# A change to a kernel

A Trainium2 kernel in Tile. Each change is traced through the code before it is run; then its result is given, and at the end why.

## The inputs

The reference program's inputs, by name, type and shape:

~~~text
x: float32 [16, 1024, 128]
adj: int32 [16, 1024, 1024]
L0_gnn_W: float32 [128, 128]
L0_gnn_a: float32 [256, 1]
L1_gnn_W: float32 [8, 128, 16]
L1_gnn_a: float32 [8, 32, 1]
L2_gnn_rel_weights: float32 [8, 128, 128]
L2_gnn_self_w: float32 [128, 128]
L2_gnn_self_b: float32 [128]
L2_gnn_ln_gamma: float32 [128]
L2_gnn_ln_beta: float32 [128]
L3_gnn_W: float32 [4, 128, 32]
~~~

## The kernel

This version passes the check below. Parts that the changes do not touch are left out, as marked.

~~~python
import math
from contextlib import ExitStack
import concourse.bass as bass
import concourse.tile as tile
from concourse import bass_isa, mybir
from concourse._compat import with_exitstack
from concourse.masks import make_identity
F32 = mybir.dt.float32
BF16 = mybir.dt.bfloat16
I32 = mybir.dt.int32
AF = mybir.ActivationFunctionType
ALU = mybir.AluOpType
AX = mybir.AxisListType
PSUM = bass.MemoryType.PSUM
P = 128
HALF = 512
EPS = 1e-5
SLOPE = 0.2
DECAY = 0.1
EXP_ROOM = 60.0
FAR = 2.0**100
def natural(nodes):
    return nodes.rearrange("(k p) f -> p k f", p=P)
class Buf:
    def __init__(self, pool, name):
        self.pool, self.name = pool, name
        self.place = self.view = None
        self.used = 0.0
        self.left = 0
        self.parts = {}
    @property
    def t(self):
        return self.view(self.place.tile) if self.view else self.place.tile
class Place:
    def __init__(self, tile):
        self.tile = tile
        self.holder = None
        self.free = 0.0
class Step:
    def __init__(self, engine, us, due, emit, lag, mode):
        self.engine, self.us, self.due, self.emit, self.lag, self.mode = engine, us, due, emit, lag, mode
        self.waits = 0
        self.next = []
        self.bufs = []
        self.ready = 0.0
        self.done = False
class Plan:
    LAG = 0.2
    SLACK = 0.00
    SWITCH = 0.1
    SAME = 43.42
    WINDOW = {"DVE": 0.32, "ACT": 0.56, "POOL": 24.74, "SP": 1.21, "PE": 0.04}
    URGENT = 87.13
    AHEAD = 4322.0
    def __init__(self):
        self.steps = []
        self.places = {}
        self.users = {}
        self.turns = {}
        self.scarce = ()
    def pool(self, name, tiles):
        self.places[name] = [Place(t) for t in tiles]
    def lent(self, pool, tile):
        buf, place = Buf(pool, "lent"), Place(tile)
        buf.place, place.holder = place, buf
        self.places[pool].append(place)
        return buf
    def user(self, pool, due, bufs, makers):
        self.users.setdefault(pool, []).append((due, bufs, makers))
    def step(self, engine, us, due, emit, reads=(), writes=(), lag=None, holds=(), floor=0.0, mode="full"):
        s = Step(engine, us, due, emit, self.LAG if lag is None else lag, mode)
        s.ready = floor
        for buf in holds:
            s.bufs.append(buf)
            buf.left += 1
        follows = set()
        for keys, writing in ((reads, False), (writes, True)):
            for key in keys:
                buf, part = key if isinstance(key, tuple) else (key, None)
                if buf not in s.bufs:
                    s.bufs.append(buf)
                    buf.left += 1
                buf.parts.setdefault(part, [None, []])
                for p, (writer, readers) in buf.parts.items():
                    if part is None or p is None or p == part:
                        if writer:
                            follows.add(writer)
                        if writing:
                            follows.update(readers)
        for keys, writing in ((reads, False), (writes, True)):
            for key in keys:
                buf, part = key if isinstance(key, tuple) else (key, None)
                if writing:
                    for p in list(buf.parts):
                        if part is None or p == part:
                            buf.parts[p] = [s, []]
                else:
                    buf.parts[part][1].append(s)
        if engine in ("ACT", "DVE") and any(buf.pool in self.scarce for buf in s.bufs):
            s.due -= self.URGENT
        follows.discard(s)
        s.waits = len(follows)
        for f in follows:
            f.next.append(s)
        self.steps.append(s)
        return s
# ... lines 107 to 120 left out
    def run(self):
        now = {}
        mode = None
# ... lines 124 to 139 left out
        while left:
# ... lines 141 to 164 left out
            s.done = True
            if s.engine == "PE":
                s.us += self.SWITCH * (s.mode != mode)
                mode = s.mode
            end = now[s.engine] = t + s.us
            for buf in s.bufs:
                buf.used = max(buf.used, end + s.lag + self.SLACK)
                buf.left -= 1
                if not buf.left:
# ... lines 174 to 176 left out
            for n in s.next:
                n.ready = max(n.ready, end if n.engine == s.engine and s.lag <= self.LAG else end + s.lag + self.SLACK)
                n.waits -= 1
                if not n.waits:
# ... lines 181 to 202 left out
):
    nc = tc.nc
    B, N, F = x.shape
    NB = N // P
    HB = NB // 2
    H1, _, D1 = w1.shape
    H3, _, D3 = w3.shape
    assert F == P and N == 2 * HALF and NB == 8
    assert (H1, D1, H3, D3) == (8, 16, 4, 32) and w0.shape[1] == P and w2.shape[1:] == (P, P)
    G1 = 4
    S3 = 1.0 / math.sqrt(D3)
    SLOT = 2 * P
# ... lines 215 to 217 left out
    const = ctx.enter_context(tc.tile_pool(name="bconst", bufs=1))
    dram = ctx.enter_context(tc.tile_pool(name="bdram", bufs=1, space=bass.MemoryType.DRAM))
    psum = ctx.enter_context(tc.tile_pool(name="bpsum", bufs=1, space=PSUM))
    wks = [psum.tile([P, 2 * HALF], F32, name=f"wk{n}") for n in range(2)]
    acc1_both = psum.tile([P, 2 * HALF], F32, name="acc1")
    acc1s = [acc1_both[:, n * HALF : (n + 1) * HALF] for n in range(2)]
    acc3s = [psum.tile([P, HALF], F32, name=f"acc3_{n}") for n in range(2)]
    ident = const.tile([P, P], F32, name="b_ident")
    far = const.tile([P, P], BF16, name="far")
    eps = const.tile([P, 1], F32, name="b_eps")
    nc.gpsimd.memset(eps, EPS)
    ones = const.tile([P, D3], F32, name="ones")
    nc.vector.memset(ones, 1.0)
    neg_one = const.tile([P, 1], F32, name="neg_one")
    nc.gpsimd.memset(neg_one, -1.0)
    warm = const.tile([P, 1], F32, name="warm")
    nc.gpsimd.memset(warm, 0.0)
    squares = const.tile([P, B * NB * 2 - NB], F32, name="squares")
    degrees = const.tile([P, B * NB, 1], F32, name="degrees")
    LATER1 = 126.77
    LATER3 = -19.68
    LATERX = 258.97
    sbuf = ctx.enter_context(tc.tile_pool(name="bsbuf", bufs=1))
    plan = Plan()
    def places(pool, count, shape, dtype=F32):
        tiles = [sbuf.tile(shape, dtype, name=f"{pool}_{n}") for n in range(count)]
        plan.pool(pool, tiles)
        return tiles
    def little(pool, shape):
        if pool not in plan.places:
            places(pool, 2, shape)
        return Buf(pool, pool)
    def constant(name, shape):
        plan.pool(name, [const.tile(shape, F32, name=name)])
        buf = Buf(name, name)
        buf.cols = shape[1]
        return buf
    w0c = constant("w0c", [P, P + 3])
    w1c = constant("w1c", [P, P + 2 * H1])
    w2c = constant("w2c", [P, 2 * P])
    w3c = constant("w3c", [P, P])
    rows = {name: constant(f"b_{name}_bc", [P, P]) for name in ("gamma", "beta", "self_b")}
    identity, farther, heated, square_of = (Buf(name, name) for name in ("ident", "far", "warm", "square"))
    for buf, t in ((identity, ident), (farther, far), (heated, warm)):
        plan.pool(buf.name, [t])
    plan.pool("square", [dram.tile([P, P], F32, name="square")])
    plan.scarce = ("wk", "acc1", "acc3")
    plan.pool("wk", wks)
    plan.pool("acc1", acc1s)
    lent = plan.lent("wk", acc1_both)
    plan.pool("acc3", acc3s)
    places("m", 6 * HB, [P, N], F8)
    places("R", 7, [P, N])
    places("z", 9, [P, N])
    places("z3", 4, [P, 2, HALF])
# ... lines 273 to 282 left out
    places("turn", 3, [P, HALF])
    places("gap", 6, [P, HALF], BF16)
    for n in range(2):
        plan.pool(f"rows{n}", [dram.tile([(1, H1)[n], N], F32, name=f"rows{n}_{m}") for m in range(2)])
    places("hd", 2, [P, NB, P + 2])
    for t in places("hh1", 2, [P, NB, H1 * W1 + PAD1]):
        nc.vector.memset(t[:, :, H1 * W1 :], 0.0)
    places("hh3", 3, [P, HB, H3 * D3])
    for t in places("y2", 1, [P, NB, 3 * P + 2], BF16):
        nc.vector.memset(t[:, :, P : P + 2], 1.0)
    step = plan.step
    def blocks(t):
        return t.rearrange("p (k c) -> p k c", k=NB)
    def halves(t):
        return t.rearrange("p (h n) -> p h n", h=2)
    def wide_gap(t):
        return t.bitcast(BF16)[:, :N]
    def blocks_of(t):
        return t.rearrange("p (k c) -> p k c", c=P)
    def transposes(pt, parts):
        for k, part in enumerate(parts):
            nc.tensor.transpose(pt[:, k * P : (k + 1) * P], part, ident)
    def products(xT, w, due, into, us, floor=0.0):
        out = Buf("wk", "products")
        cols = w.cols
        def emit():
            for k in range(HB):
                nc.tensor.matmul(
                    out.t[:, k * SLOT : k * SLOT + cols],
                    lhsT=xT.t[:, k * P : (k + 1) * P],
                    rhs=w.t,
                    start=True,
                    stop=True,
                )
        step("PE", us, due - 42.13, emit, [xT, w], [out], holds=[into], floor=floor)
        return out, lambda: out.t.rearrange("p (k c) -> p k c", c=SLOT)[:, :, :cols]
    def turned(x_nat, chunk, due):
        pt, xT = Buf("wk", "pt"), Buf("xTc", "xTc")
        step(
            "PE", 0.44, due - 52.2, lambda: transposes(pt.t, [x_nat.t[:, chunk * HB + k, :] for k in range(HB)]),
            [(x_nat, chunk), xT, identity], [pt],
        )
        step("ACT", 0.47, due + 19.59, lambda: nc.scalar.copy(xT.t, pt.t[:, :HALF]), [pt], [xT])
        return xT
    def over_partitions(v, op, shape, due, op_us=None):
        got = little(f"all{shape[1]}", shape)
        step("POOL", 0.6 if op_us is None else op_us, due - 256.91, lambda: nc.gpsimd.partition_all_reduce(got.t, v.t, P, op), [v, heated], [got], lag=0.6)
        return got
    def sums(y, half, tot, due):
        ks = slice(half * HB, (half + 1) * HB)
        step(
            "DVE", 0.62, due - 13.18, lambda: nc.vector.tensor_reduce(tot.t[:, ks], y.t[:, ks, :], AX.X, ALU.add),
            [(y, half)], [(tot, half)],
        )
    def layernorm(y, tot, due, rest=None, half=None):
        off, squared, rstd, shift = (little(n, [P, NB]) for n in ("off", "squared", "rstd", "shift"))
        junk = little("junk", [P, P])
        ks = slice(0, NB) if half is None else slice(half * HB, (half + 1) * HB)
        pairs = range(ks.start // 2, ks.stop // 2)
        tot_of = (tot, half)
        def minus_mean():
            if rest:
                nc.vector.scalar_tensor_tensor(
                    off.t, in0=tot.t, scalar=-1.0 / F, in1=rest.t, op0=ALU.mult, op1=ALU.add
                )
            else:
                nc.vector.tensor_scalar(off.t[:, ks], tot.t[:, ks], -1.0 / F, None, ALU.mult)
        step("DVE", 0.1, due - 236.47, minus_mean, [tot_of, rest] if rest else [tot_of], [off])
        def square(pair):
            for k in (2 * pair, 2 * pair + 1):
                nc.scalar.activation(
                    junk.t, y.t[:, k, :], AF.Square, bias=off.t[:, k : k + 1], accum_out=squared.t[:, k : k + 1]
                )
        for pair in pairs:
            step(
                "ACT", 1.05, due + pair - 6.55, lambda pair=pair: square(pair), [off, (y, pair // 2)], [(squared, pair), junk]
            )
        due += 4
# ... lines 361 to 366 left out
        step(
            "ACT", 0.17, due - 217.77,
            lambda: nc.scalar.activation(about.t[:, ks], about.t[:, ks], AF.Exp, scale=-0.5), [], [about],
        )
        step(
# ... lines 372 to 376 left out
        def newton():
            y0, y1 = about.t[:, ks], rstd.t[:, ks]
            nc.vector.tensor_tensor(y1, y0, y0, ALU.mult)
            nc.vector.tensor_tensor(y1, y1, var.t[:, ks], ALU.mult)
            nc.vector.scalar_tensor_tensor(y1, in0=y1, scalar=1.5, in1=y0, op0=ALU.add, op1=ALU.mult)
            nc.vector.tensor_tensor(shift.t[:, ks], off.t[:, ks], y1, ALU.mult)
        step("DVE", 0.35, due - 474.69, newton, [about, var, off], [rstd, shift])
        def apply(pair):
            for k in (2 * pair, 2 * pair + 1):
                nc.scalar.activation(
                    y.t[:, k, :], y.t[:, k, :], AF.Identity, bias=shift.t[:, k : k + 1], scale=rstd.t[:, k : k + 1]
                )
        for pair in pairs:
            step("ACT", 0.77, due + pair - 6.15, lambda pair=pair: apply(pair), [shift, rstd], [(y, pair // 2)])
    def rows_everywhere(r, flat, count, due):
        pt, rT = Buf("wk", "pt"), Buf("rT", "rT")
        kept = Buf(f"rows{int(count > 1)}", "rows")
        step(
            "PE", 0.2, due + 269.89, lambda: nc.tensor.transpose(pt.t[: count * NB, :P], flat(r.t), ident), [r, rT, identity], [pt]
        )
        step("ACT", 0.2, due - 282.01, lambda: nc.scalar.copy(rT.t[: count * NB, :], pt.t[: count * NB, :P]), [pt], [rT])
        step(
            "SP", 0.5, due - 721.27,
            lambda: nc.sync.dma_start(
                out=kept.t.rearrange("h (k p) -> (h k) p", p=P), in_=rT.t[: count * NB, :]
            ),
            [rT], [kept], lag=2.5,
        )
        return kept
    def load(due, into, out, in_, part=None):
        step("SP", 0.45, due - 48.89, lambda: nc.sync.dma_start(out=out(), in_=in_), [], [(into, part)], lag=3.0)
    def constants(due):
        none = Buf("z", "none")
        step("DVE", 0.2, due - 932.32, lambda: nc.vector.memset(none.t[:, :P], 0.0), [], [none])
        for n, (out_, in_) in enumerate(
            (
                (lambda: square_of.t, lambda: none.t[:, :P]),
                (lambda: square_of.t.rearrange("p q -> (p q)")[:: P + 1].rearrange("(p c) -> p c", c=1), lambda: ones[:, :1]),
                (lambda: ident, lambda: square_of.t),
            )
        ):
            step(
                "ACT", 0.1, due - 1208.47,
                lambda out_=out_, in_=in_: nc.scalar.dma_start(out=out_(), in_=in_()),
                [none] if n == 0 else [square_of] if n == 2 else [], [square_of] if n < 2 else [identity], lag=2.5,
            )
            if n == 0:
                def table():
                    nc.scalar.preload_act_table_set("natural_log_exp_and_others")
                    nc.scalar.activation(warm, warm, AF.Exp)
                step("ACT", 1.5, due - 840, table, [], [heated])
        step("DVE", 0.2, due - 74.81, lambda: nc.vector.tensor_scalar(far, ident, -FAR, None, ALU.mult), [identity], [farther])
        step(
            "POOL", 0.5, due - 989.31, lambda: nc.gpsimd.partition_all_reduce(warm, warm, P, bass_isa.ReduceOp.add),
            [], [heated],
        )
    def weights(due):
        t = Buf("z", "prep")
        load(due - 1904.86, w0c, lambda: w0c.t[:, :P], w0, 0)
        load(due - 1680.94, t, lambda: t.t[:, : 2 * P], a0.rearrange("k o -> (k o)").partition_broadcast(P), 0)
        def joined0():
            w = w0c.t[:, :P].unsqueeze(1).to_broadcast([P, 2, P])
            a, aw = (t.t[:, n : n + 2 * P].rearrange("p (k u) -> p k u", k=2) for n in (0, 2 * P))
            nc.vector.tensor_tensor(aw, a, w, ALU.mult)
            nc.vector.tensor_reduce(w0c.t[:, P : P + 2], aw, AX.X, ALU.add)
            nc.vector.memset(w0c.t[:, P + 2 :], -1.0 / F)
# ... lines 443 to 447 left out
        def joined1():
            a = u.t[:, : 2 * P].rearrange("p (h k d) -> p h k d", h=H1, k=2)
            aw = u.t[:, 2 * P : 4 * P].rearrange("p (k h d) -> p k h d", k=2, h=H1)
            for k in range(2):
                nc.vector.tensor_tensor(
                    aw[:, k], a[:, :, k, :], w1c.t[:, :P].rearrange("p (h o) -> p h o", h=H1), ALU.mult
                )
            nc.vector.tensor_reduce(w1c.t[:, P:], aw.rearrange("p k h d -> p (k h) d"), AX.X, ALU.add)
# ... lines 456 to 460 left out
        pt = Buf("wk", "pt")
        step("PE", 0.2, due + 255.16, lambda: transposes(pt.t, [u.t[:, 4 * P : 5 * P]]), [(u, 2), identity], [pt])
        step("ACT", 0.2, due + 130.43, lambda: nc.scalar.copy(w2c.t[:, :P], pt.t[:, :P]), [pt], [(w2c, 1)])
        load(due + 208.66, w3c, lambda: w3c.t.rearrange("p (h d) -> p h d", h=H3), w3.rearrange("h f d -> f h d"))
        for name, row in (("gamma", gamma), ("beta", beta)):
            load(due - 60.09, rows[name], lambda name=name: rows[name].t, row.partition_broadcast(P))
    def row_by_products(r, into, ks=range(NB)):
        def emit():
            for k in ks:
                nc.tensor.matmul(
                    into.t[:, k * P : (k + 1) * P], lhsT=r()[:, k : k + 1].to_broadcast([P, P]), rhs=ident,
                    start=True, stop=True,
                )
        return emit
    graphs = [{} for _ in range(B)]
    def before0(b, due):
        G = graphs[b]
        G["m"] = [Buf("m", f"m_{b}_{j}") for j in range(NB)]
        def masks(js, due, after):
            for j in js:
                m = G["m"][j]
                step(
                    "POOL", 0.55, due - 60 + 5 * j + 252.46,
                    lambda m=m, j=j: nc.gpsimd.dma_start(out=m.t, in_=adjT[b, j * P : (j + 1) * P, :]),
                    after, [m], lag=(5.0 + j if j < 4 else 1.6 + 1.05 * j) if b == 0 else 8.0 + 1.05 * j if b == 1 else 5.6,
                    floor=0.0 if b < 2 else 124 * b - 110 + 5 * j,
                )
# ... lines 488 to 494 left out
        for chunk in range(2):
            xT = Buf("xT0", "xT0")
            step(
# ... lines 498 to 500 left out
                ),
                [], [xT], lag=3.5,
            )
            ps, view = products(xT, w0c, due + 96.33, hd, 1.2, 0.0 if b < 2 else 118 * b - 130)
# ... lines 505 to 520 left out
        step("DVE", 0.1, due - 157.36, lambda: nc.vector.tensor_reduce(top.t, hd.t[:, :, P + 1], AX.X, ALU.max), [hd], [top])
# ... lines 522 to 555 left out
        def scaled(pair):
            for k in (2 * pair, 2 * pair + 1):
                nc.scalar.activation(hd.t[:, k, :P], hd.t[:, k, :P], AF.Copy, scale=hd.t[:, k, P : P + 1])
# ... lines 559 to 561 left out
    def layer0(b, due):
        G = graphs[b]
# ... lines 564 to 569 left out
            def weights(j, z, cols=cols):
                nc.vector.scalar_tensor_tensor(
                    z.t[:, (j % 2) * HALF : (j % 2 + 1) * HALF],
                    in0=R0.t[:, cols],
                    scalar=q.t[:, j : j + 1],
                    in1=m[j].t[:, cols],
                    op0=ALU.max,
                    op1=ALU.mult,
                )
            def weighted(j, z, av=av):
                for k in range(HB):
                    at = (j % 2) * HALF + k * P
                    nc.tensor.matmul(
                        av[k // 2].t.rearrange("p (k c) -> p k c", k=2)[:, k % 2, : P + 1],
                        lhsT=z.t[:, at : at + P],
                        rhs=hd.t[:, j, : P + 1],
                        start=j == 0 and k % 2 == 0,
                        stop=j == NB - 1 and k % 2 == 1,
                        skip_group_check=True,
                    )
# ... lines 590 to 598 left out
                def share(n=n, rd=rd, half=half, av=av):
                    for k in range(2):
                        nc.scalar.activation(
                            y.t[:, half * HB + 2 * n + k, :],
                            av[n].t.rearrange("p (k c) -> p k c", k=2)[:, k, :P],
                            AF.Relu,
                            scale=rd.t[:, k, :],
                            accum_out=tot.t[:, half * HB + 2 * n + k : half * HB + 2 * n + k + 1],
                        )
# ... lines 608 to 623 left out
    def before1(b, due):
        G = graphs[b]
# ... lines 626 to 628 left out
        def heads():
            return hh.t[:, :, : H1 * W1].rearrange("p k (h c) -> p k h c", c=W1)
# ... lines 631 to 658 left out
        def rows():
            nc.vector.tensor_tensor(
                r.t,
                e.t[:, :, :H1].rearrange("p k h -> p h k"),
                most.t.unsqueeze(2).to_broadcast([P, H1, NB]),
                ALU.add,
            )
            nc.vector.tensor_scalar(r.t, r.t, 0.0, None, ALU.max)
# ... lines 667 to 702 left out
    def layer1(b, due, span):
        G = graphs[b]
# ... lines 705 to 709 left out
            def weights(j, c, z, g=g):
                h = g * G1 + c
                nc.vector.scalar_tensor_tensor(
                    z.t, in0=G["R"][h].t, scalar=q.t[:, j, h : h + 1], in1=m[j].t, op0=ALU.max, op1=ALU.mult
                )
            def weighted(j, half, zs, g=g, av=av):
                for c in reversed(range(G1)):
                    at = W1 * (g * G1 + c)
                    nc.tensor.matmul(
                        av[half].t[32 * c : 32 * c + 32, :],
                        lhsT=hh.t[:, j, at : at + 32],
                        rhs=zs[c].t[:, half * HALF : (half + 1) * HALF],
                        start=j == 0,
                        stop=j == NB - 1,
                    )
# ... lines 725 to 755 left out
            def pn(pt=pt):
                return blocks(pt.t).rearrange("p k (c w) -> p k c w", c=G1)
# ... lines 758 to 771 left out
    def last1(b, due):
        G = graphs[b]
# ... lines 774 to 791 left out
    def layer2(b, due):
        G = graphs[b]
# ... lines 794 to 836 left out
            def summed(k, half=half, ps=ps):
                rows_i = slice((half * HB + k) * P, (half * HB + k + 1) * P)
                for j in range(NB):
                    for n, part in enumerate((slice(0, P + 1), second, third)):
                        nc.tensor.matmul(
                            ps.t[:, k * SLOT : k * SLOT + part.stop - part.start],
                            lhsT=m[j].t[:, rows_i],
                            rhs=y2.t[:, j, part],
                            start=j == 0 and n == 0,
                            stop=j == NB - 1 and n == 2,
                            skip_group_check=True,
                        )
# ... lines 849 to 897 left out
    def before3(b, due):
        G = graphs[b]
        x3 = G["x3"]
        hhs = G["hh3"] = [Buf("hh3", f"hh3_{b}_{n}") for n in range(2)]
        whTs = G["whT"] = [Buf("whT", f"whT_{b}_{n}") for n in range(2)]
        turns = G["turn"] = [Buf("turn", f"turn_{b}_{n}") for n in range(2)]
        for chunk in range(2):
            xT, ps = turned(x3, chunk, due + chunk + 50.99), Buf("wk", "h3")
            hh, whT, turn = hhs[chunk], whTs[chunk], turns[chunk]
            step(
                "PE", 0.91, due + chunk - 11.97,
                lambda xT=xT, ps=ps: nc.tensor.matmul(ps.t[:, :HALF], lhsT=w3c.t, rhs=xT.t, start=True, stop=True),
                [xT, w3c], [ps], holds=[hh, whT, turn],
# ... lines 911 to 915 left out
            def turned_groups(h, turn=turn, whT=whT):
                rows_h = slice(h * D3, (h + 1) * D3)
                into, of = blocks_of(turn.t[rows_h, :]), blocks_of(whT.t[rows_h, :])
                nc.scalar.copy(into[:, :, h * D3 :], of[:, :, : P - h * D3])
                if h:
                    nc.scalar.copy(into[:, :, : h * D3], of[:, :, P - h * D3 :])
            pt = Buf("wk", "pt")
            for h in range(H3):
                step("ACT", 0.72 if h else 0.63, due + chunk + 175.16, lambda h=h, f=turned_groups: f(h), [whT], [(turn, h)])
            step(
                "PE", 0.44, due + chunk - 790.16,
                lambda turn=turn, pt=pt: transposes(pt.t, [turn.t[:, k * P : (k + 1) * P] for k in range(HB)]),
                [turn], [pt],
# ... lines 929 to 934 left out
        due += 5
        sq, norms, bound = Buf("short", "sq"), little("norms", [P, NB * H3]), little("bound", [P, 1])
        low = G["low"] = little("low", [P, 1])
        def squared():
            for n, hh in enumerate(hhs):
                nc.scalar.activation(
                    sq.t[:, n * HALF : (n + 1) * HALF], hh.t.rearrange("p k c -> p (k c)"), AF.Square
                )
        step("ACT", 1.08, due - 232.47, squared, hhs, [sq])
        def largest():
            nc.vector.tensor_reduce(norms.t, sq.t.rearrange("p (n d) -> p n d", d=D3), AX.X, ALU.add)
            nc.vector.tensor_reduce(bound.t, norms.t, AX.X, ALU.max)
        step("DVE", 1.35, due - 266.18, largest, [sq], [norms, bound])
        most = over_partitions(bound, bass_isa.ReduceOp.max, [P, 1], due + 5.69, 1.4)
        def lowered():
            nc.vector.tensor_scalar(low.t, most.t, -S3, EXP_ROOM, ALU.mult, ALU.add)
            nc.vector.tensor_scalar(low.t, low.t, 0.0, None, ALU.min)
        step("DVE", 0.25, due + 120.08, lowered, [most], [low])
    def layer3(b, due, span):
        G = graphs[b]
        x3, m, whTs, turns, low, hhs = G["x3"], G["m"], G["whT"], G["turn"], G["low"], G["hh3"]
        tot = little("tot", [P, NB])
        gaps = []
        for half in range(2):
            cols = slice(half * HALF, (half + 1) * HALF)
            av = [Buf("acc3", f"av3_{g}") for g in range(2)]
            late = (b, half) >= (B - 2, 0)
            def missing(j, gap, half=half, cols=cols):
                at = b * NB * 2 + (j if b == B - 1 else j * 2 + half)
                nc.scalar.activation(
                    gap.t, m[j].t if b == B - 1 else m[j].t[:, cols], AF.Square, bias=neg_one, accum_out=squares[:, at : at + 1], saturate=False
                )
            def scores(j, gap, sc, whT=whTs[half], cols=cols):
                for h in range(H3):
                    for r in range(4):
                        rows_r, c = slice(r * 32, (r + 1) * 32), (r + h) % 4
                        nc.tensor.matmul(
                            sc[h // 2].t[c * 32 : (c + 1) * 32, (h % 2) * HALF : (h % 2 + 1) * HALF],
                            lhsT=far[rows_r, rows_r],
                            rhs=gap.t[rows_r, cols] if b == B - 1 else gap.t[rows_r, :],
                            start=True,
                            stop=False,
                            skip_group_check=True,
                        )
                for r in range(2):
                    for h in range(H3):
                        rows_h = slice(h * D3, (h + 1) * D3)
                        nc.tensor.matmul(
                            sc[h // 2].t[r * 64 : (r + 1) * 64, (h % 2) * HALF : (h % 2 + 1) * HALF],
                            lhsT=turns[j // HB].t[rows_h, j % HB * P + r * 64 : j % HB * P + (r + 1) * 64],
                            rhs=whT.t[rows_h, :],
                            start=False,
                            stop=True,
                            skip_group_check=True,
                        )
            def weighted(j, g, z, av=av):
                for h in range(2):
                    at = D3 * (2 * g + h)
                    for n, lhsT in enumerate((hhs[j // HB].t[:, j % HB, at : at + D3], ones)):
                        at = 64 * h + 32 * n
                        nc.tensor.matmul(
                            av[g].t[at : at + 32, :],
                            lhsT=lhsT,
                            rhs=z.t[:, h, :],
                            start=j == 0,
                            stop=j == NB - 1,
                        )
            def values(j, zs, av=av):
                for h in range(H3):
                    nc.tensor.matmul(
                        av[0].t[32 * h : 32 * h + 32, :],
                        lhsT=hhs[j // HB].t[:, j % HB, h * D3 : (h + 1) * D3],
                        rhs=zs[h // 2].t[:, h % 2, :],
                        start=j == 0,
                        stop=j == NB - 1,
                    )
            def totals(j, zs, av=av):
                for h in range(H3):
                    nc.tensor.matmul(
                        av[1].t[32 * h : 32 * h + 32, :],
                        lhsT=ones,
                        rhs=zs[h // 2].t[:, h % 2, :],
                        start=j == 1,
                        stop=j == NB - 1,
                    )
            for j in range(NB):
                at = due + span * (half * NB + j) / (2 * NB)
                sc = [Buf("wk", f"sc_{g}") for g in range(2)]
                zs = [Buf("R" if late else "z3", f"z3_{g}") for g in range(2)]
                for z in zs:
                    z.view = halves if late else None
                if b < B - 1:
                    gap = Buf("gap", "gap")
                else:
                    if half == 0:
                        gaps.append(Buf("z", "gap"))
                        gaps[j].view = wide_gap
                    gap = gaps[j]
                if b < B - 1:
                    step(
                        "ACT", 0.68, at + 292.54, lambda j=j, gap=gap, f=missing: f(j, gap), [m[j]], [gap], floor=60.0 + 100 * b
                    )
                elif half == 0:
                    step("ACT", 1.15, at + 240.29, lambda j=j, gap=gap, f=missing: f(j, gap), [m[j], G["x2"]], [gap])
                step(
                    "PE", 1.31, at - 62.24, lambda j=j, gap=gap, sc=sc, f=scores: f(j, gap, sc),
                    [gap, whTs[half], turns[j // HB], low, farther], sc, mode="rows",
                )
                for g in (0, 1):
                    step(
                        "ACT", 1.0, at - 2.69,
                        lambda g=g, sc=sc, zs=zs: nc.scalar.activation(
                            zs[g].t.rearrange("p h n -> p (h n)"), sc[g].t, AF.Exp, bias=low.t, scale=S3
                        ),
                        [sc[g], low], [zs[g]],
                    )
                for g in () if late else (0, 1):
                    step(
                        "PE", 0.87, at + LATER3 + 103.93, lambda j=j, g=g, z=zs[g], f=weighted: f(j, g, z),
                        [zs[g], hhs[j // HB]], [av[g]], mode="32 columns",
                    )
                if not late:
                    continue
                step(
                    "PE", 0.87, at + LATERX - 128.05, lambda j=j, zs=zs, f=values: f(j, zs),
                    [*zs, hhs[j // HB]], [av[0]], mode="32 columns",
                )
# ... lines 1062 to 1069 left out
                step(
                    "PE", 0.87, at + LATERX + 113.48, lambda j=j, zs=even, f=totals: f(j, zs),
                    even, [av[1]], mode="32 columns",
                )
# ... lines 1074 to 1082 left out
            step(
                "PE", 0.93, at - 23.5,
                lambda oT=oT, pt=pt: transposes(pt.t, [oT.t[:, k * P : (k + 1) * P] for k in range(NB)]),
                [oT], [pt],
            )
            def share(pt=pt, rd=rd, o=o, late=late):
                pn = blocks(pt.t).rearrange("p m (c w) -> p m c w", c=2)
                if late:
                    pn, rh = blocks(pt.t).rearrange("p m (h w) -> p m h w", h=H3), rd.t.rearrange("p m c o -> p (m c) o")
                    rh = rh.rearrange("p (k h) o -> p k h o", h=H3)
                    nc.vector.reciprocal(rh, pn[:, HB:, :, :1])
                    nc.vector.tensor_tensor(
                        o.t.rearrange("p k (h d) -> p k h d", h=H3), pn[:, :HB], rh.to_broadcast([P, HB, H3, D3]), ALU.mult
                    )
                    return
                nc.vector.reciprocal(rd.t, pn[:, :, :, D3 : D3 + 1])
                for g in range(2):
                    of_g = slice(g * HB, (g + 1) * HB)
                    nc.vector.tensor_tensor(
                        o.t.rearrange("p k (h d) -> p k h d", h=H3)[:, :, 2 * g : 2 * g + 2, :],
                        pn[:, of_g, :, :D3],
                        rd.t[:, of_g].to_broadcast([P, HB, 2, D3]),
                        ALU.mult,
                    )
            step("DVE", 1.07, at + 32.31, share, [pt], [rd, o])
            ks = slice(half * HB, (half + 1) * HB)
            step(
                "DVE", 0.72, at + 5.56,
# ... lines 1111 to 1114 left out
            if b == B - 1:
                layernorm(x3, tot, at + 311.81, half=half)
                step(
                    "SP", 1.0, at + 405.06,
                    lambda ks=ks: nc.sync.dma_start(out=natural(out[b])[:, ks, :], in_=x3.t[:, ks, :]),
                    [(x3, half)], [], lag=2.5,
                )
        if b < B - 1:
            layernorm(x3, tot, due + span + 39.89)
            step(
                "SP", 2.0, due + span - 119.83, lambda: nc.sync.dma_start(out=natural(out[b]), in_=x3.t), [x3], [], lag=2.5
            )
    PERIOD = 131.1
# ... lines 1128 to 1130 left out
        at = b * PERIOD
# ... lines 1132 to 1142 left out
    both = const.tile([P, 2], F32, name="b_both")
    nc.vector.tensor_reduce(both[:, 0:1], squares, AX.X, ALU.add)
    nc.vector.tensor_reduce(both[:, 1:2], degrees.rearrange("p n c -> p (n c)"), AX.X, ALU.add)
    more = const.tile([P, 1], F32, name="b_more")
# ... lines 1147 to 1167 left out
):
    nc = tc.nc
    B, N, F = x.shape
    NB = N // P
    HB = NB // 2
    H1, _, D1 = w1.shape
    H3, _, D3 = w3.shape
    R = w2.shape[0]
# ... lines 1176 to 1179 left out
    const = ctx.enter_context(tc.tile_pool(name="const", bufs=1))
    dram = ctx.enter_context(tc.tile_pool(name="dram", bufs=1, space=bass.MemoryType.DRAM))
    wk_pool = ctx.enter_context(tc.tile_pool(name="wk", bufs=2, space=PSUM))
    acc1_pool = ctx.enter_context(tc.tile_pool(name="acc1", bufs=2, space=PSUM))
    acc_pool = ctx.enter_context(tc.tile_pool(name="acc", bufs=2, space=PSUM))
    def psum2(name):
        return wk_pool.tile([P, 2 * HALF], F32, tag="wk", name=name)
    def psum1(pool, name):
        return pool.tile([P, HALF], F32, tag="acc", name=name)
    ident = const.tile([P, P], F32, name="ident")
    make_identity(nc, ident)
    neg_half = const.tile([P, NB], F32, name="neg_half")
    nc.gpsimd.memset(neg_half, -0.5)
    w0_sb = const.tile([P, P], F32, name="w0_sb")
    nc.sync.dma_start(out=w0_sb, in_=w0)
    w1_sb = const.tile([P, H1, D1], F32, name="w1_sb")
    nc.sync.dma_start(out=w1_sb, in_=w1.rearrange("h f o -> f h o"))
    w2_sb = const.tile([P, R - 1, P], F32, name="w2_sb")
    nc.sync.dma_start(out=w2_sb, in_=w2[1:R].rearrange("r f d -> f r d"))
    w3_sb = const.tile([P, H3, D3], F32, name="w3_sb")
    nc.sync.dma_start(out=w3_sb, in_=w3.rearrange("h f d -> f h d"))
    rows = {}
    for name, row in (("b", self_b), ("gamma", gamma), ("beta", beta)):
        rows[name] = const.tile([P, P], F32, name=f"{name}_bc")
        nc.sync.dma_start(out=rows[name], in_=row.partition_broadcast(P))
    self_wT = const.tile([P, P], F32, name="self_wT")
    wa0 = const.tile([P, 2], F32, name="wa0")
    wa1 = const.tile([P, 2 * H1], F32, name="wa1")
    with tc.tile_pool(name="prep", bufs=1) as prep:
        sw = prep.tile([P, P], F32, name="sw")
# ... lines 1210 to 1213 left out
        a0_bc = prep.tile([P, 2, P], F32, name="a0_bc")
# ... lines 1215 to 1218 left out
        t0 = prep.tile([P, 2, P], F32, name="t0")
        nc.vector.tensor_tensor(t0, a0_bc, w0_sb.unsqueeze(1).to_broadcast([P, 2, P]), ALU.mult)
        nc.vector.tensor_reduce(wa0, t0, AX.X, ALU.add)
        a1_bc = prep.tile([P, H1, 2, D1], F32, name="a1_bc")
# ... lines 1223 to 1226 left out
        t1 = prep.tile([P, 2, H1, D1], F32, name="t1")
# ... lines 1228 to 1230 left out
    wa0_bc = const.tile([P, P], F32, name="wa0_bc")
    nc.vector.tensor_copy(wa0_bc, wa0[:, 0:1].to_broadcast([P, P]))
    wa1_bc = const.tile([P, H1, P], F32, name="wa1_bc")
    nc.vector.tensor_copy(wa1_bc, wa1[:, :H1].unsqueeze(2).to_broadcast([P, H1, P]))
    largest = const.tile([P, B * NB], F32, name="largest")
    cmax = const.tile([P, 1], F32, name="cmax")
    def blocks(t):
        return t.rearrange("p (k c) -> p k c", k=NB)
    def transposed(pool, x_nat, name, **where):
        pt = psum2(f"pt_{name}")
        for k in range(NB):
            nc.tensor.transpose(pt[:, k * P : (k + 1) * P], x_nat[:, k, :], ident)
        xT = pool.tile([P, N], F32, **({"tag": "xT"} | where), name=f"xT_{name}")
        nc.scalar.copy(xT, pt)
        return xT
    def project(xT, w, tag):
        ps = psum2(f"ps_{tag}")
        for k in range(NB):
            nc.tensor.matmul(
                ps[:, k * P : (k + 1) * P], lhsT=xT[:, k * P : (k + 1) * P], rhs=w, start=True, stop=True
            )
        return blocks(ps)
    def few_columns(pool, xT, w, cols, tag):
# ... lines 1254 to 1262 left out
        got = pool.tile([P, NB, cols], F32, tag=f"few{cols}", name=f"few_{tag}")
        nc.vector.tensor_copy(got.rearrange("p k c -> p (k c)"), ps[:, : NB * cols])
        return got
    def spread(lhsT, xT, tag):
        ps = psum2(f"ps_{tag}")
        for h in range(2):
            cols = slice(h * HALF, (h + 1) * HALF)
            nc.tensor.matmul(ps[:, cols], lhsT=lhsT, rhs=xT[:, cols], start=True, stop=True)
        return ps
    def over_partitions(pool, v, op, tag):
        got = pool.tile(list(v.shape), F32, tag=f"all{v.shape[1]}", name=f"all_{tag}")
        nc.gpsimd.partition_all_reduce(got, v, P, op)
        return got
    def layernorm(pool, small, y, tag, out_tag="nat"):
        stats = small.tile([P, NB, 6], F32, tag="stats", name=f"stats_{tag}")
        mv = small.tile([P, NB, 2], F32, tag="mv", name=f"mv_{tag}")
# ... lines 1279 to 1281 left out
        rstd = small.tile([P, NB], F32, tag="rstd", name=f"rstd_{tag}")
        nc.vector.tensor_scalar(rstd, mv[:, :, 1], EPS, None, ALU.add)
        nc.gpsimd.tensor_tensor(rstd, rstd, neg_half, ALU.pow)
        got = pool.tile([P, NB, P], F32, tag=out_tag, name=f"ln_{tag}")
# ... lines 1286 to 1291 left out
    with (
        tc.tile_pool(name="adj0", bufs=2 * NB) as adj_pool,
        tc.tile_pool(name="p0", bufs=2) as p_pool,
        tc.tile_pool(name="sb0", bufs=2) as sb,
        tc.tile_pool(name="sm0", bufs=2) as small,
    ):
        def layer0(b):
            xb = sb.tile([P, NB, P], F32, tag="x", name=f"x_{b}")
            nc.sync.dma_start(out=xb, in_=natural(x[b]))
            adj = []
            for j in range(NB):
                a = adj_pool.tile([P, N], I32, tag="adj", name=f"adj0_{b}_{j}")
# ... lines 1304 to 1307 left out
            tmax = small.tile([P, 1], F32, tag="tmax", name=f"tmax_{b}")
            nc.vector.tensor_reduce(tmax, t, AX.X, ALU.max)
            tmax = over_partitions(small, tmax, bass_isa.ReduceOp.max, f"t0_{b}")
            rel = small.tile([P, NB], F32, tag="rel", name=f"rel_{b}")
            nc.vector.tensor_scalar(rel, t, tmax, None, ALU.subtract)
            q = small.tile([P, NB], F32, tag="q", name=f"q_{b}")
            nc.scalar.activation(q, rel, AF.Exp, scale=1.0 - SLOPE)
            d = small.tile([P, NB], F32, tag="d", name=f"d_{b}")
            nc.scalar.activation(d, rel, AF.Exp, scale=SLOPE)
            s = spread(wa0_bc, xT, f"s0_{b}")
            r = sb.tile([P, N], F32, tag="r", name=f"r_{b}")
# ... lines 1319 to 1321 left out
            hd = sb.tile([P, NB, P + 1], F32, tag="hd", name=f"hd_{b}")
# ... lines 1323 to 1326 left out
            p = p_pool.tile([P, NB, N], F32, tag="p", name=f"p0_{b}")
# ... lines 1328 to 1334 left out
            y = sb.tile([P, NB, P], F32, tag="y", name=f"y0_{b}")
            for k0 in range(0, NB, 2):
# ... lines 1337 to 1347 left out
                rd = small.tile([P, 2, 1], F32, tag="rd0", name=f"rd0_{b}_{k0}")
# ... lines 1349 to 1354 left out
            kept = dram.tile([N, F], F32, name=f"x1_{b}")
# ... lines 1356 to 1359 left out
        top = small.tile([P, 1], F32, tag="top", name="top")
        nc.vector.tensor_reduce(top, largest, AX.X, ALU.max)
        nc.gpsimd.partition_all_reduce(cmax, top, P, bass_isa.ReduceOp.max)
    adj_pool = ctx.enter_context(tc.tile_pool(name="adj", bufs=8))
    sb = ctx.enter_context(tc.tile_pool(name="sb", bufs=2))
    nat1 = ctx.enter_context(tc.tile_pool(name="nat1", bufs=3))
    nat = ctx.enter_context(tc.tile_pool(name="nat", bufs=4))
    zp = ctx.enter_context(tc.tile_pool(name="z", bufs=5))
    small = ctx.enter_context(tc.tile_pool(name="sm", bufs=2))
    def lowered(bound, tag):
        low = small.tile([P, 1], F32, tag=f"low{tag[0]}", name=f"low_{tag}")
        nc.vector.tensor_scalar(low, bound, -1.0, EXP_ROOM, ALU.mult, ALU.add)
        nc.vector.tensor_scalar(low, low, 0.0, None, ALU.min)
        return low
    def back(av, tag):
        pt = psum2(f"pb_{tag}")
        for g, ps in enumerate(av):
            oT = sb.tile([P, HALF], F32, tag="oT", name=f"oT_{tag}_{g}")
            nc.scalar.copy(oT, ps)
            for k in range(HB):
                at = (g * HB + k) * P
                nc.tensor.transpose(pt[:, at : at + P], oT[:, k * P : (k + 1) * P], ident)
        return blocks(pt)
    def layer1(b, got):
        x1 = nat1.tile([P, NB, P], F32, tag="nat", name=f"x1in_{b}")
# ... lines 1385 to 1387 left out
        top = small.tile([P, 2 * H1], F32, tag="top1", name=f"top1_{b}")
        nc.vector.tensor_reduce(top, e.rearrange("p k c -> p c k"), AX.X, ALU.max)
        top = over_partitions(small, top, bass_isa.ReduceOp.max, f"e1_{b}")
        both = small.tile([P, H1], F32, tag="both", name=f"both_{b}")
        nc.vector.tensor_tensor(both, top[:, :H1], top[:, H1:], ALU.add)
        bound = small.tile([P, 1], F32, tag="bound1", name=f"bound1_{b}")
# ... lines 1394 to 1396 left out
        hh = sb.tile([P, NB, H1, 2 * D1], F32, tag="hh", name=f"hh1_{b}")
        nc.vector.tensor_copy(hh[:, :, :, :D1], h.rearrange("p k (h o) -> p k h o", h=H1))
        nc.gpsimd.memset(hh[:, :, :, D1:], 1.0)
        kind = sb.tile([P, NB, N], BF16, tag="kind", name=f"kind_{b}")
        o = nat1.tile([P, NB, H1, D1], F32, tag="nat", name=f"o1_{b}")
        for half in range(2):
            cols = slice(half * HALF, (half + 1) * HALF)
            e_i = []
            for g in range(2):
                eg = sb.tile([P, G1, HALF], F32, tag="ei", bufs=3, name=f"ei_{b}_{half}_{g}")
# ... lines 1407 to 1420 left out
            def weighted(j, g, z):
                for c in range(G1):
                    nc.tensor.matmul(
                        av[g][32 * c : 32 * c + 32, :],
                        lhsT=hh[:, j, g * G1 + c, :],
                        rhs=z[:, c, :],
                        start=j == 0,
                        stop=j == NB - 1,
                    )
            ready = None
            for j in range(NB):
                a = adj_pool.tile([P, HALF], I32, tag="adj", name=f"adj_{b}_{half}_{j}")
                nc.sync.dma_start(out=a, in_=adjT[b, j * P : (j + 1) * P, cols])
                nc.scalar.copy(kind[:, j, cols], a)
                tw = sb.tile([P, HALF], F32, tag="tw", name=f"tw_{b}_{half}_{j}")
                nc.vector.tensor_scalar(tw, a, cmax, DECAY, ALU.subtract, ALU.mult)
                nc.scalar.activation(tw, tw, AF.Exp)
                for g in range(2):
                    z = zp.tile([P, G1, HALF], F32, tag="z", name=f"z1_{b}_{half}_{j}_{g}")
# ... lines 1440 to 1467 left out
            rd = small.tile([P, 2 * HB, G1, 1], F32, tag="rd1", name=f"rd1_{b}_{half}")
# ... lines 1469 to 1478 left out
        m = nat1.tile([P, NB, P], F32, tag="nat", name=f"m1_{b}")
# ... lines 1480 to 1485 left out
    def layer2(b, x2, kind, got):
        xT = transposed(sb, x2, f"2_{b}")
        total = nat.tile([P, NB, P], F32, tag="nat", name=f"total_{b}")
# ... lines 1489 to 1491 left out
        def values(r):
            ps = project(xT, w2_sb[:, r - 1, :], f"y2_{b}_{r}")
            y = sb.tile([P, NB, 3 * P + 2], BF16, tag="y2", name=f"y2_{b}_{r}")
            hi, mid, lo = y[:, :, :P], y[:, :, P + 2 : 2 * P + 2], y[:, :, 2 * P + 2 :]
            rest = nat.tile([P, NB, P], F32, tag="nat", name=f"rest_{b}_{r}")
            nc.gpsimd.memset(y[:, :, P : P + 2], 1.0)
            nc.scalar.copy(hi, ps)
            nc.vector.tensor_tensor(rest, ps, hi, ALU.subtract)
            nc.scalar.copy(mid, rest)
            nc.vector.tensor_tensor(lo, rest, mid, ALU.subtract)
            return y[:, :, : P + 1], mid, lo
        def of_relation(r, half):
            mask = zp.tile([P, NB, HALF], BF16, tag="z", name=f"mask_{b}_{r}_{half}")
            nc.vector.tensor_scalar(
                mask, kind[:, :, half * HALF : (half + 1) * HALF], float(r), None, ALU.is_equal
            )
            return mask
        def add_means(r, half, parts, mask):
            for k0 in range(0, HB, 2):
# ... lines 1511 to 1523 left out
                rd = small.tile([P, 2, 1], F32, tag="rd2", name=f"rd2_{b}_{r}_{half}_{k0}")
# ... lines 1525 to 1547 left out
    def layer3(b, x3, kind):
# ... lines 1549 to 1551 left out
        hh = sb.tile([P, NB, H3, 2 * D3], F32, tag="hh", name=f"hh3_{b}")
        nc.vector.tensor_copy(hh[:, :, :, :D3], wh)
        nc.gpsimd.memset(hh[:, :, :, D3:], 1.0)
        sq = nat.tile([P, NB, H3, D3], F32, tag="nat", name=f"sq_{b}")
        nc.gpsimd.tensor_tensor(sq, hh[:, :, :, :D3], hh[:, :, :, :D3], ALU.mult)
        norms = small.tile([P, NB * H3], F32, tag="norms", name=f"norms_{b}")
        nc.vector.tensor_reduce(norms, sq.rearrange("p k h d -> p (k h) d"), AX.X, ALU.add)
        bound = small.tile([P, 1], F32, tag="bound3", name=f"bound3_{b}")
# ... lines 1560 to 1563 left out
        whT = sb.tile([P, N], F32, tag="whT", bufs=1, name=f"whT_{b}")
        nc.scalar.copy(whT, spread(w, xT, f"whT_{b}"))
        o = nat.tile([P, NB, H3, D3], F32, tag="nat", name=f"o3_{b}")
        for half in range(2):
            cols = slice(half * HALF, (half + 1) * HALF)
            av = [psum1(acc_pool, f"av3_{b}_{half}_{g}") for g in range(2)]
            def weighted(j, z):
                for h in range(H3):
                    c = 64 * (h % 2)
                    nc.tensor.matmul(
                        av[h // 2][c : c + 64, :],
                        lhsT=hh[:, j, h, :],
                        rhs=z[:, h, :],
                        start=j == 0,
                        stop=j == NB - 1,
                    )
            ready = None
            for j in range(NB):
                z = zp.tile([P, H3, HALF], F32, tag="z", name=f"z3_{b}_{half}_{j}")
# ... lines 1583 to 1610 left out
            rd = small.tile([P, 2 * HB, 2, 1], F32, tag="rd3", name=f"rd3_{b}_{half}")
# ... lines 1612 to 1623 left out
    def layers23(b, got):
        yield from layer2(b, got["x2"], got["kind"], got)
        yield from layer3(b, got["x3"], got["kind"])
    def in_turn(*works):
        works = list(works)
        while works:
            works = [w for w in works if next(w, works) is not works]
# ... lines 1631 to 1636 left out
def tile_adj_resnorm(ctx: ExitStack, tc: tile.TileContext, x, adjT, *weights_and_out, xT):
    nc = tc.nc
    verdict = ctx.enter_context(tc.tile_pool(name="verdict", bufs=1))
    wrong = verdict.tile([P, 1], I32, name="wrong")
    tile_binary(tc, x, xT, adjT, *weights_and_out, wrong)
    other = nc.values_load(wrong[0:1, 0:1], min_val=0, max_val=1)
    with tc.If(other > 0):
        tile_general(tc, x, adjT, *weights_and_out)
_INS = [
# ... lines 1646 to 1658 left out
def kernel(**inputs):
# ... lines 1660 to 1664 left out
    def given(name, a):
        a = np.ascontiguousarray(a)
        arrays[f"in_{name}_dram"] = a
        return nc.dram_tensor(f"in_{name}_dram", a.shape, mybir.dt.from_np(a.dtype), kind="ExternalInput").ap()
# ... lines 1669 to 1673 left out
    args.append(nc.dram_tensor("out_dram", x.shape, F32, kind="ExternalOutput").ap())
# ... lines 1675 to 1679 left out
~~~

## The check

Each version is built for the chip and then run in the instruction-level simulator with its race detector on. The run must end, and the outputs must be finite and agree with the reference within bounds. A version can fail by a data race, a semaphore race, a deadlock, NaN or inf, wrong values, a read of memory that it has not written, or a refusal by the build. The simulator fills memory that was never written with NaN and refuses most reads of bytes that still belong to an earlier tile. Tile gives a tile its slot at its first write; tiles of one tag take their slots in the order in which the code first writes them, while other ready work may be reordered; a deadlock over slots is found when the kernel is built. The race detector takes semaphore waits and drains, with what follows from them, as order. Queue order serves between TensorE's matmuls and transposes, except in the row-tile case below; on another engine it does not order a compute instruction's write after an earlier compute instruction's read, whatever the distance. It also counts as data races, when nothing orders them, two engines on one PSUM bank and 32-partition quadrant, reads included; two matmuls from different row tiles of one tiling mode into one bank and quadrant; and two Pool instructions in which different Q7 cores both read or both write the same 16 partitions, the cores being counted from each operand's start partition. A wait on an engine's compute instruction covers its earlier compute instructions. Most reads of SBUF or PSUM bytes last written under another tensor's name are refused, padding included.

## Change 1, to the kernel above

~~~diff
--- before.py
+++ after.py
@@ -976,12 +976,12 @@
                             stop=False,
                             skip_group_check=True,
                         )
-                for r in range(2):
-                    for h in range(H3):
+                for h in range(H3):
+                    for c in range(4):
                         rows_h = slice(h * D3, (h + 1) * D3)
                         nc.tensor.matmul(
-                            sc[h // 2].t[r * 64 : (r + 1) * 64, (h % 2) * HALF : (h % 2 + 1) * HALF],
-                            lhsT=turns[j // HB].t[rows_h, j % HB * P + r * 64 : j % HB * P + (r + 1) * 64],
+                            sc[h // 2].t[c * 32 : (c + 1) * 32, (h % 2) * HALF : (h % 2 + 1) * HALF],
+                            lhsT=turns[j // HB].t[rows_h, j % HB * P + c * 32 : j % HB * P + (c + 1) * 32],
                             rhs=whT.t[rows_h, :],
                             start=False,
                             stop=True,
@@ -1037,7 +1037,7 @@
                 elif half == 0:
                     step("ACT", 1.15, at + 240.29, lambda j=j, gap=gap, f=missing: f(j, gap), [m[j], G["x2"]], [gap])
                 step(
-                    "PE", 1.31, at - 62.24, lambda j=j, gap=gap, sc=sc, f=scores: f(j, gap, sc),
+                    "PE", 1.15, at - 62.24, lambda j=j, gap=gap, sc=sc, f=scores: f(j, gap, sc),
                     [gap, whTs[half], turns[j // HB], low, farther], sc, mode="rows",
                 )
                 for g in (0, 1):
~~~

### Trace

1. The diff, hunk by hunk.
- Hunk 1, in `scores` of `layer3`: the accumulating loop goes from 2×4 matmuls of 64 output partitions (`r` outer, `h` inner) to 4×4 matmuls of 32 output partitions (`h` outer, `c` inner). It touches the PSUM tiles `sc[0]`, `sc[1]` (pool "wk"), the column slice of `turns[j // HB]`, and the TensorE tile shape. `rhs`, `start=False` and `stop=True` stay.
- Hunk 2: the planned duration of the `scores` step goes from 1.31 to 1.15, which touches the order in which `Plan.run` emits steps.

2. Banks. `wks` are `[P, 2 * HALF]` fp32, 4 KiB per partition, two banks each. Head h writes `sc[h // 2]` at columns `(h % 2) * HALF`: h=0 is bank A0, h=1 is A1, h=2 is B0, h=3 is B1. Each matmul writes 512 fp32, exactly one bank.

3. Operands. `rows_h` starts at 0, 32, 64, 96, so K=32 and the row tile is h. The output starts at `c * 32`, so the column tile is c. `lhsT` is 32×32 and `rhs` is 32×512, both in SBUF with the same start partition. For j=0 the `lhsT` columns are 0:32 up to 96:128; for j=5, `turns[1]` columns 128:256; for j=7, c=3, columns 480:512, inside the 512 of `turn`. These are the same bytes that the 64-wide slices covered, written by `turned_groups` for every h. The shape is legal and matches the first loop's shape.

4. Values. Does each quadrant receive the right sum? The first loop writes, for each h, quadrants `c = (r + h) % 4`, all four, with `start=True`. The Trainium skill, page "PSUM — Partial Sum Buffer", states that such a matmul clears the written-bits only for its bank and the quadrants it writes, then sets them on its columns. Each of the 16 bank-quadrants gets exactly one `start=True` write over all 512 columns. The second loop adds once onto each. Output partition `c*32+i` takes `lhsT` column `j % HB * P + c*32 + i`, the same mapping as `r*64+i` before. The arithmetic is unchanged.

5. Row tiles per bank and quadrant. The first loop has `lhsT=far[rows_r, rows_r]`, row tile r, 32×32 mode. For bank h and quadrant c, r = (c − h) mod 4. The second loop writes the same bank and quadrant from row tile h, now also in 32×32 mode.
- h=0, A0: c=0 has rows 0 then 0; c=1 has 1 then 0; c=2 has 2 then 0; c=3 has 3 then 0.
- h=1, A1: c=0 has 3 then 1; c=1 has 0 then 1; c=2 has 1 then 1; c=3 has 2 then 1.
- h=2, B0: c=0 has 2 then 2; c=1 has 3 then 2; c=2 has 0 then 2; c=3 has 1 then 2.
- h=3, B1: c=0 has 1 then 3; c=1 has 2 then 3; c=2 has 3 then 3; c=3 has 0 then 3.
The rows agree only where c = 2h mod 4, so 12 of the 16 pairs come from different row tiles.

6. Does anything order those pairs? All 32 matmuls are emitted back to back inside `scores` on TensorE. The second loop's other inputs are `turns` and `whT`, written by ScalarE, and a wait on ScalarE's copies does not follow from the completion of the first loop's matmuls. Tile gives two TensorE instructions queue order only, and the check excludes queue order across row tiles and counts two matmuls from different row tiles of one tiling mode into one bank and quadrant as a race. The same PSUM page says that different row tiles cannot use one bank at once and that software must synchronise them. In the earlier version the second loop had 64-column tiles, a different tiling mode from the first loop's 32×32, so the rule did not pair them. The change puts both loops in one mode. The first such pair is h=0, r=1 (A0, partitions 32:64, row tile 1) against h=0, c=1 (row tile 0), in the first `scores` call, b=0, half=0, j=0.

7. Within the new loop, each bank is written from the single row tile h on four distinct quadrants, so those 16 are disjoint from one another.

8. Hunk 2. The number enters `end = now[s.engine] = t + s.us` and moves the ready times. The read, write and hold lists are unchanged, so `follows` and `waits` are the same edges, and a place is freed only at `if not buf.left`. The selection lines of `run` are left out. The emission order may shift, and Tile derives its semaphores from whatever order results.

9. Weighing. Shapes, bounds, written-bits and values hold (steps 3, 4), and no space is added. The row-tile conflict of steps 5 and 6 follows from the loop indices alone and is met on every schedule, at the first `scores` call. A fault from the shifted plan is only possible and ranks below it. The forecast is a PSUM bank conflict reported as a data race between the `far` matmuls and the new 32-column matmuls.

Verdict before the run: it fails with a data race (chance of passing: 9 in 100).

### Result

The version failed with a data race.

~~~text
PsumBankConflict: PSUM bank conflict (core 0): PE WRITE(wk0_67) and the earlier PE WRITE(wk0_67) both use PSUM bank 0, partitions 32-63, and nothing orders them: the earlier instruction is PE instruction #943 and engine PE is only synchronized with PE instructions through #927. PSUM collision: two Tensor Engine matmuls from different row tiles (stationary operands at SBUF partitions 32 and 0, tiling mode 32x32) write the same PSUM bank quadrant (partitions 32-63 and 32-63) without ordering. The PE array runs different row tiles of one tiling mode concurrently; on trn2 this is NRT error 1004 (PSUM_COLLISION) at 4 or more fp32 columns per matmul and silently wrong sums at 1-2 columns.
Prior Instruction I-1559 :  PE Matmult out=[dt.float32@wk0_67_set+32768:[[1024, 32], [1, 512]]] in=[dt.bfloat16@gap_0_159_set+16384:[[512, 32], [1, 512]], dt.bfloat16@far_73_set+4128:[[128, 32], [1, 32]]] start_tensor_calc=True stop_tensor_calc=False tile_size=(32, 32) tile_position=(32, 32) ldweights=False 
Current Instruction I-1575 :  PE Matmult out=[dt.float32@wk0_67_set+32768:[[1024, 32], [1, 512]]] in=[dt.float32@whT_0_153_set:[[512, 32], [1, 512]], dt.float32@turn_0_156_set+32:[[512, 32], [1, 32]]] start_tensor_calc=False stop_tensor_calc=True tile_size=(32, 32) tile_position=(0, 32) 
~~~

## Trying a fix

Step 6 named this pair: prior I-1559 is the `far` matmul at position (32, 32), current I-1575 the `turns` matmul at (0, 32), both 32x32, in `wk0_67` bank 0, partitions 32-63. PE is synchronized only through #927, so #943 is unordered.

~~~diff
--- before.py
+++ after.py
@@ -971,6 +971,6 @@
                         nc.tensor.matmul(
                             sc[h // 2].t[c * 32 : (c + 1) * 32, (h % 2) * HALF : (h % 2 + 1) * HALF],
-                            lhsT=far[rows_r, rows_r],
-                            rhs=gap.t[rows_r, cols] if b == B - 1 else gap.t[rows_r, :],
+                            lhsT=far[:, rows_r],
+                            rhs=gap.t[:, cols] if b == B - 1 else gap.t[:, :],
                             start=True,
                             stop=False,
~~~

The `far` matmuls now contract over 128 partitions, so their mode is 128x32, as in `weighted`; the 32-column loop stays 32x32, and the two no longer share a tiling mode. `far` is zero off its diagonal and `gap` is finite, so the sums hold. The quadrants and start flags stay, and no space is added. The remaining risks are a detector rule across these two modes and a fault hidden behind the first. Chance of passing: 88 in 100.

The patched version passed the check.

The run confirms that the conflict is gone, that the 32-column loop agrees with the reference, and that the full-height `far` matmuls build; the patched version was not run on a chip. The patch cures the fault by taking the two loops out of one tiling mode, without adding a wait. It gives up the separate row tiles of the `far` loop and keeps the change's own loop. The duration 1.15 was not tested alone.

## Why change 1 failed

The rule stands in the message and in the Trainium skill, page "PSUM — Partial Sum Buffer": two matmuls from different row tiles of one tiling mode may not write one bank and quadrant unordered. The `far` loop was already there before the change; what kept it apart was the second loop's 64-column shape, another tiling mode. A chip is exposed too: that page reports error 1004 from 4 fp32 columns, and these matmuls write 512 (not run).

The trace in hindsight. Steps 5 and 6 decided it: the table of row tiles recounts to 12 differing pairs, and the pair named first is the one reported. That the call is b=0, half=0, j=0 is likely, since the message does not name it. Step 6's statement that ScalarE writes `whT` rested on left-out lines of `before3`, and step 8 on the left-out selection lines of `run`. The patched version bears out step 4's mapping for the second loop; with the 32-row `far` matmuls beside it, the values were not reached, as the run stopped at the conflict.

To carry over. When a change alters the tile shape of matmuls that write a PSUM bank which other matmuls also write, list for each bank and quadrant the row tile and tiling mode of every writer. Two different row tiles of one mode on the same bank and quadrant are not ordered by the TensorE queue.
